# A change to a kernel

A Trainium2 kernel in raw Bass. Each change is traced through the code before it is run; then its result is given, and at the end why.

## The inputs

From the reference program:

~~~python
kernel_name = 'mk_gnn_resnorm_d4_gnn_r64_be6ec7'
~~~

The reference program's inputs, by name, type and shape:

~~~text
x: float32 [50000, 128]
src: int32 [12500]
dst: int32 [12500]
edge_attr_128: float32 [12500, 128]
edge_type_8: int32 [12500]
L0_gnn_W1: float32 [384, 128]
L0_gnn_b1: float32 [128]
L0_gnn_W2: float32 [128, 128]
L0_gnn_b2: float32 [128]
L0_gnn_U1: float32 [256, 128]
L0_gnn_ub1: float32 [128]
L0_gnn_U2: float32 [128, 128]
L0_gnn_ub2: float32 [128]
L0_gnn_gamma: float32 [128]
L0_gnn_beta: float32 [128]
L1_gnn_W: float32 [128, 256]
L1_gnn_b: float32 [128]
L2_gnn_W_rel: float32 [8, 128, 128]
L2_gnn_W_self_w: float32 [128, 128]
L2_gnn_W_self_b: float32 [128]
L3_gnn_W1: float32 [256, 128]
L3_gnn_b1: float32 [128]
L3_gnn_W2: float32 [128, 1]
L3_gnn_b2: float32 [1]
L3_gnn_Wl: float32 [128, 128]
L3_gnn_bl: float32 [128]
~~~

## The kernel

This version passes the check below. Parts that the changes do not touch are left out, as marked.

~~~python
import concourse.bass as bass
from concourse import mybir
from contextlib import ExitStack
F32, BF16, I32, U32 = mybir.dt.float32, mybir.dt.bfloat16, mybir.dt.int32, mybir.dt.uint32
ALU = mybir.AluOpType
ACT = mybir.ActivationFunctionType
N, E, D, R = 50000, 12500, 128, 8
P, T = 125, 4
B = P * T
G = E // B
AW = 132
SINK = B
EPS = 1e-5
TABLES = "natural_log_exp_and_others"
Q = N // G // B
# ... lines 16 to 24 left out
class Banks:
# ... lines 26 to 32 left out
    def free(self, eng, g, k):
        before = max(n for n in range(k - self.K, k) if self.of[n % self.K] == self.of[k])
        if not (isinstance(g, int) and self.K * g + before < 0):
            eng.wait_ge(self.read, self.K * g + before + 1)
def index(ap):
    return bass.IndirectOffsetOnAxis(ap=ap, axis=0)
# ... lines 39 to 42 left out
def allocate(nc, m, ctx, prefix):
    m.spent, m.fresh = m.spent + m.fresh, []
    def sb(name, shape, dt=F32):
        return ctx.enter_context(nc.sbuf_tensor(f"{prefix}_{name}", shape, dt))
# ... lines 47 to 49 left out
    def pool_sem(name):
        return m.ctx.enter_context(nc.semaphore(f"{prefix}_{name}"))
# ... lines 52 to 70 left out
        sb, sem, pool_sem = allocate(nc, m, ctx, "setup")
# ... lines 72 to 147 left out
            pe.wait_ge(raw_in, 48)
            pe.wait_ge(made, 10)
            for i in range(3):
                nc.tensor.transpose(m.pm[0][:, i * D:(i + 1) * D], raw[:, i, :], m.ident[:, :]).then_inc(turned, 1)
class Dedupe:
    def __init__(self, nc, m, sb, sem, lead, width):
# ... lines 154 to 160 stand in the diff
        self.split_part, self.split_done = sem("split_part"), sem("split_done")
        if lead:
            self.early = sb("early", [P, T, P], BF16)
            self.off = sb("off", [P, T])
            self.lidx = [sb(f"lidx{i}", [P, T], U32) for i in range(2)]
            self.early_done, self.cnt_mm = sem("early_done"), sem("cnt_mm")
            self.off_done, self.lidx_done = sem("off_done"), sem("lidx_done")
    def dve_same(self, dve, g, par, ids):
        nc, m = self.nc, self.m
        if self.lead:
            dve.wait_ge(self.lidx_done, g)
# ... lines 172 to 196 stand in the diff
        nc, m = self.nc, self.m
        dve.wait_ge(self.lidx_done, g)
        nc.vector.tensor_tensor(self.off[:, :], m.sink[:, :], self.key[:, :], ALU.subtract).then_inc(self.off_done, 1)
        dve.wait_ge(self.cnt_mm, g + 1)
        dve.wait_ge(self.off_done, 3 * g + 1)
        nc.vector.scalar_tensor_tensor(self.off[:, :], m.pz[0:P, 0:T], 0.5, self.off[:, :], ALU.is_gt,
                                       ALU.mult).then_inc(self.off_done, 1)
        dve.wait_ge(self.off_done, 3 * g + 2)
        nc.vector.tensor_tensor(self.off[:, :], self.off[:, :], self.key[:, :], ALU.add).then_inc(self.off_done, 1)
        dve.wait_ge(self.off_done, 3 * g + 3)
        dve.wait_ge(stored, nth(16, g, par) - 16)
        if not (isinstance(g, int) and g < 2):
# ... lines 209 to 211 left out
    def upper(x):
        return x.bitcast(BF16).rearrange("p t (n h) -> p t n h", h=2)[:, :, :, 1]
    def pool_split(self, pool, g, msg):
        nc = self.nc
        pool.wait_ge(self.sum_mm, g)
        nc.gpsimd.tensor_tensor(self.rest[0][:, :, :], msg, self.upper(msg), ALU.subtract).then_inc(self.split_part, 1)
# ... lines 218 to 224 stand in the diff
        pe.wait_ge(self.sum_copied, 2 * g)
        parts = [self.upper(x) for x in (msg, self.rest[0][:, :, :], self.rest[1][:, :, :])]
        for i in range(T):
# ... lines 228 to 234 stand in the diff
        act.wait_ge(self.sum_mm, g + 1)
        for i in range(2):
            self.nc.scalar.copy(dst[:, 2 * i:2 * i + 2, 0:self.width],
                                self.m.pa[i][0:P, 0:2 * AW].rearrange("p (c n) -> p c n", c=2)[:, :, 0:self.width]
                                ).then_inc(self.sum_copied, 1)
def act_softplus(nc, act, exp_done, n, z, buf, bias):
# ... lines 241 to 247 left out
def edges_mlp(nc, m, a):
    with ExitStack() as ctx:
        sb, sem, pool_sem = allocate(nc, m, ctx, "p0")
# ... lines 251 to 254 left out
        xT = [sb(f"xT{i}", [128, B]) for i in range(7)]
        hid = sb("hid", [128, B])
        dhid = [[sb(f"dhid{i}{q}", [128, B]) for q in range(Q)] for i in range(2)]
        msg = sb("msg", [P, T, AW])
# ... lines 259 to 268 left out
        t_done, t_copied = sem("t_done"), sem("t_copied")
        mm_done, mm_read = sem("mm_done"), sem("mm_read")
        exp_done, ln_done, low_done, prepared = sem("exp_done"), sem("ln_done"), sem("low_done"), sem("prepared")
        sp_began, pool_began = sem("sp_began"), sem("pool_began")
        dd = Dedupe(nc, m, sb, sem, lead=True, width=AW)
        J, K = 7, 10
# ... lines 275 to 283 left out
        def _(sp):
# ... lines 285 to 287 left out
            def load(g, par):
                until(src_in[par], nth(64, g, par) - 64)
                until(dst_in[par], nth(64, g, par) - 64)
                if not (isinstance(g, int) and g < 2):
                    until(dd.same_done, g - 1)
                    until(t_done, J * (g - 1))
# ... lines 294 to 297 left out
                sp.dma_start(dd.krow[par][:, :], a["src"][bass.ds(B * g, B)].partition_broadcast(P)
# ... lines 299 to 303 left out
            def store(g, par, more=True):
# ... lines 305 to 316 left out
                until(dd.lidx_done, g + 1)
                sp.dma_start(m.lead[0][bass.ds(g, 1), :, :].rearrange("g p n -> (g p) n"),
                             dd.lidx[par][:, :].bitcast(I32)).then_inc(lead_stored[par], 16)
# ... lines 320 to 338 left out
        def _(pool):
            clear_spent(pool, m)
            def gather(g, par):
                pool.wait_ge(ids_in[par], nth(48, g, par))
                pool.wait_ge(x_stored[par], nth(16, g, par) - 16)
                if not (isinstance(g, int) and g < 2):
                    pool.wait_ge(t_done, J * (g - 1))
                settled(pool, pool_began)
                for s, got in ((0, src_in), (1, dst_in)):
                    for j in range(T):
                        k = T * s + j
                        pool.indirect_dma_start(out=gx[par][:, k, :], out_offset=None, in_=a["x"][:, :],
                                                in_offset=index(ids[par][:, k:k + 1].bitcast(U32))
                                                ).then_inc(got[par], 16)
            def scatter(g, par):
                pool.wait_ge(dd.lidx_done, g + 1)
                pool.wait_ge(dd.sum_copied, 2 * (g + 1))
                pool.wait_ge(summed, 64 * g)
                settled(pool, pool_began)
                for j in range(T):
                    pool.indirect_dma_start(out=m.table[0][:, :], out_offset=index(dd.lidx[par][:, j:j + 1]),
                                            in_=out[par][:, j, :], in_offset=None, compute_op=ALU.add
                                            ).then_inc(summed, 16)
            def split(g):
                pool.wait_ge(mm_read, K * g + 4 + 1)
                dd.pool_split(pool, g, msg[:, :, :])
            def turn(g, par, more=True):
                split(g)
                if more:
                    gather(g + 2, par)
                scatter(g, par)
# ... lines 370 to 372 left out
            turn(0, 0)
            with pool.Fori(1, G - 2, 2) as g:
                turn(g, 1)
                turn(g + 1, 0)
            turn(G - 2, 1, False)
            turn(G - 1, 0, False)
            pool.wait_ge(summed, 64 * G)
        @block.tensor
        def _(pe):
            def turn(g, par, k, tiles):
                pe.wait_ge(t_copied, J * g + k + 1)
                bank = m.pt[(par * J + k) % 2]
                for j in range(T):
                    last = nc.tensor.transpose(bank[:, j * P:(j + 1) * P], tiles(j), m.ident[0:P, 0:P])
                last.then_inc(t_done, 1)
            def node_hidden(g, k):
                q = NODE[k]
                pe.wait_ge(t_copied, J * g + 3 + q + 3)
                banks.free(pe, g, k)
                nc.tensor.matmul(banks.bank(k)[:, 0:B], m.u1[:, 0, :], xT[3 + q][:, :], start=True,
                                 stop=True).then_inc(mm_done, 1)
            def node_output(g, par, q):
# ... lines 395 to 397 left out
                nc.tensor.matmul(banks.bank(6 + q)[:, 0:B], m.u2[:, :], dhid[par][q][:, :], start=True,
                                 stop=True).then_inc(mm_done, 1)
            def first_turns(g, par):
                pe.wait_ge(src_in[par], nth(64, g, par))
                turn(g, par, 0, lambda j: gx[par][:, j, :])
                pe.wait_ge(dst_in[par], nth(64, g, par))
                turn(g, par, 1, lambda j: gx[par][:, T + j, :])
                pe.wait_ge(ea_in[par], nth(16, g, par))
                turn(g, par, 2, lambda j: ea[par][:, j, :])
                pe.wait_ge(dx_in[par], nth(32, g, par))
                turn(g, par, 3, lambda j: dx[par][:, j, :])
            def step(g, par):
                pe.wait_ge(t_copied, J * g + 2 + 3)
                banks.free(pe, g, 0)
                for c in range(3):
                    last = nc.tensor.matmul(banks.bank(0)[:, 0:B], m.w1[:, c, :], xT[c][:, :], start=(c == 0),
                                            stop=(c == 2))
                last.then_inc(mm_done, 1)
                turn(g, par, 4, lambda j: dx[par][:, T + j, :])
                node_hidden(g, 1)
                turn(g, par, 5, lambda j: dx[par][:, 2 * T + j, :])
# ... lines 419 to 425 stand in the diff
                nc.tensor.matmul(banks.bank(4)[0:P, :], m.ones3[:, 0:P], m.b2row[:, :], start=True, stop=False)
                for j in range(T):
                    last = nc.tensor.matmul(banks.bank(4)[0:P, j * D:(j + 1) * D], hid[:, j * P:(j + 1) * P], m.w2[:, :],
                                            start=False, stop=(j == T - 1))
                last.then_inc(mm_done, 1)
                node_hidden(g, 5)
                if not (isinstance(g, int) and g == G - 1):
# ... lines 433 to 444 stand in the diff
            act.sem_inc(t_copied, 2)
            def copy(g, par, k):
                act.wait_ge(t_done, J * g + k + 1)
                if not (isinstance(g, int) and g == 0):
                    used = 0 if k < 3 else [n for n in NODE if NODE[n] == k - 3][0]
                    act.wait_ge(mm_done, K * (g - 1) + used + 1)
                nc.scalar.copy(xT[k][:, :], m.pt[(par * J + k) % 2][:, 0:B]).then_inc(t_copied, 1)
            def softplus(g, k, buf, bias):
                act.wait_ge(mm_done, K * g + k + 1)
                act_softplus(nc, act, exp_done, 5 * g + HID[k] + 1, banks.bank(k)[:, 0:B], buf, bias
                             ).then_inc(ln_done, 1)
            def sums(g, par):
                if not (isinstance(g, int) and g < 2):
                    act.wait_ge(summed, 64 * (g - 1))
                dd.act_sum(act, g, out[par])
            def step(g, par):
                if not (isinstance(g, int) and g == 0):
                    act.wait_ge(mm_done, K * (g - 1) + 4 + 1)
                softplus(g, 0, hid[:, :], m.b_b1)
                act.wait_ge(h_stored[par], nth(64, g, par) - 64)
                copy(g, par, 4)
                softplus(g, 1, dhid[par][0][:, :], m.b_ub1)
                copy(g, par, 5)
                softplus(g, 2, dhid[par][1][:, :], m.b_ub1)
                copy(g, par, 6)
                if not (isinstance(g, int) and g == 0):
# ... lines 471 to 473 left out
                if not (isinstance(g, int) and g == G - 1):
                    for k in range(4):
                        copy(g + 1, 1 - par, k)
            for k in range(4):
                copy(0, 0, k)
# ... lines 479 to 481 left out
        def _(dve):
            nc.vector.memset(msg[:, :, D:AW], 0.0).then_inc(prepared, 1)
            dve.wait_ge(prepared, 1)
            nc.vector.memset(msg[:, :, D:D + 1], 1.0).then_inc(prepared, 1)
            def finish(g, k, buf, bias):
                dve.wait_ge(ln_done, 5 * g + HID[k] + 1)
                dve_softplus(nc, dve, low_done, 5 * g + HID[k] + 1, banks.bank(k)[:, 0:B], buf, bias
                             ).then_inc(mm_read, 1)
            def step(g, par):
# ... lines 491 to 494 left out
                dve.wait_ge(mm_done, K * g + 5)
                dve.wait_ge(dd.sum_mm, g)
                nc.vector.tensor_copy(msg[:, :, 0:D], banks.bank(4)[0:P, :].rearrange("p (t n) -> p t n", t=T)
                                      ).then_inc(mm_read, 1)
                dve.wait_ge(ids_in[par], nth(48, g, par))
                dd.dve_same(dve, g, par, ids[par][:, 0:T])
                finish(g, 5, dhid[par][3][:, :], m.b_ub1)
                for q in range(Q):
                    if q == 3:
                        dd.dve_lead(dve, g, par, lead_stored[par], summed)
                    dve.wait_ge(mm_done, K * g + 7 + q)
                    nc.vector.bn_stats(m.stats[:, bass.ds(Q * g + q, 1), :].rearrange("p a b -> p (a b)"),
                                       banks.bank(6 + q)[:, 0:B]).then_inc(mm_read, 1)
            each_step(dve, step)
def nodes_mlp(nc, m, a):
    with ExitStack() as ctx:
        sb, sem, pool_sem = allocate(nc, m, ctx, "p1")
# ... lines 512 to 515 left out
        xT = [sb(f"xT{i}", [128, B]) for i in range(4)]
        h1 = [[sb(f"h1{i}{e}", [128, B]) for e in range(2)] for i in range(2)]
        h0 = sb("h0", [128, B])
# ... lines 519 to 526 left out
        t_done, t_copied = sem("t_done"), sem("t_copied")
        mm_done, mm_read = sem("mm_done"), sem("mm_read")
# ... lines 529 to 532 left out
        J, K = 4, 5
# ... lines 534 to 538 left out
        def _(sp):
# ... lines 540 to 542 left out
            def load(g, par):
                if not (isinstance(g, int) and g < 2):
                    until(ga_in[par], nth(128, g, par) - 128)
                    until(t_done, J * (g - 1))
# ... lines 547 to 578 left out
        def _(pool):
            clear_spent(pool, m)
            def step(g, par):
                pool.wait_ge(ids_in[par], nth(32, g, par))
                if not (isinstance(g, int) and g < 2):
                    pool.wait_ge(t_done, J * (g - 1))
                    pool.wait_ge(deg_done, g - 1)
                settled(pool, pool_began)
                for k in range(2 * T):
                    pool.indirect_dma_start(out=ga[par][:, k, :], out_offset=None, in_=m.table[0][:, :],
                                            in_offset=index(ids[par][:, k:k + 1].bitcast(U32))).then_inc(ga_in[par], 16)
# ... lines 590 to 605 left out
        def _(pe):
            def turn(g, k, tiles):
                pe.wait_ge(t_copied, J * g + k + 1)
                for j in range(T):
                    last = nc.tensor.transpose(m.pt[k % 2][:, j * P:(j + 1) * P], tiles(j), m.ident[0:P, 0:P])
                last.then_inc(t_done, 1)
            def hidden(g, k, x, sums=None):
                banks.free(pe, g, k)
                last = nc.tensor.matmul(banks.bank(k)[:, 0:B], m.u1[:, 0, :], xT[x][:, :], start=True, stop=sums is None)
                if sums is not None:
                    last = nc.tensor.matmul(banks.bank(k)[:, 0:B], m.u1[:, 1, :], xT[sums][:, :], start=False, stop=True)
                last.then_inc(mm_done, 1)
            def output(g, k, hid):
# ... lines 619 to 623 left out
                last.then_inc(mm_done, 1)
# ... lines 625 to 633 left out
            def step(g, par):
                pe.wait_ge(xs_in[par], nth(16, g, par))
                turn(g, 0, lambda j: xs[par][:, j, :])
                pe.wait_ge(ga_in[par], nth(128, g, par))
                turn(g, 1, lambda j: ga[par][:, j, 0:D])
                pe.wait_ge(t_copied, J * g + 0 + 3)
                hidden(g, 0, 0)
                turn(g, 2, lambda j: xs[par][:, T + j, :])
                pe.wait_ge(t_copied, J * g + 1 + 3)
                hidden(g, 1, 0, 1)
                turn(g, 3, lambda j: ga[par][:, T + j, 0:D])
                pe.wait_ge(t_copied, J * g + 3 + 3)
                hidden(g, 2, 2, 3)
                if not (isinstance(g, int) and g == 0):
# ... lines 648 to 653 left out
        def _(act):
            nc.scalar.preload_act_table_set(TABLES)
            act.sem_inc(t_copied, 2)
            def copy(g, k):
                act.wait_ge(t_done, J * g + k + 1)
                act.wait_ge(mm_done, K * g)
                nc.scalar.copy(xT[k][:, :], m.pt[k % 2][:, 0:B]).then_inc(t_copied, 1)
            def softplus(g, k, buf):
                act.wait_ge(mm_done, K * g + k + 1)
                act_softplus(nc, act, exp_done, 3 * g + k + 1, banks.bank(k)[:, 0:B], buf, m.b_ub1).then_inc(ln_done, 1)
            def step(g, par):
                copy(g, 0)
                copy(g, 1)
                softplus(g, 0, h0[:, :])
                act.wait_ge(h_stored[par], nth(32, g, par) - 32)
                copy(g, 2)
                softplus(g, 1, h1[par][0][:, :])
                copy(g, 3)
# ... lines 672 to 674 left out
        def _(dve):
            def finish(g, k, buf):
                dve.wait_ge(ln_done, 3 * g + k + 1)
                dve_softplus(nc, dve, low_done, 3 * g + k + 1, banks.bank(k)[:, 0:B], buf, m.b_ub1).then_inc(mm_read, 1)
# ... lines 679 to 682 left out
            def step(g, par):
# ... lines 684 to 688 left out
                if not (isinstance(g, int) and g == 0):
# ... lines 690 to 695 left out
                dve.wait_ge(mm_done, K * g + 4)
                nc.vector.tensor_copy(base[:, :, :], u0).then_inc(mm_read, 1)
                dve.wait_ge(mm_done, K * g + 5)
# ... lines 699 to 705 left out
        sb, sem, pool_sem = allocate(nc, m, ctx, "bn")
# ... lines 707 to 763 left out
def layers(nc, m, a, phase, out):
    plan = dense_plan(phase)
    S = len(plan)
    with ExitStack() as ctx:
        sb, sem, pool_sem = allocate(nc, m, ctx, f"l{phase}")
        ends = [("end", e) for e in range(2)]
        nodes = [("node", s, l) for s in range(S) for l in (3, 2, 1, 0)]
        if S == 2:
            units = [ends[0]] + nodes[0:4] + [ends[1]] + nodes[4:8]
        elif S == 1:
            units = ends + nodes
        else:
            units = ends
        U = len(units)
        def turns_of(u):
# ... lines 779 to 802 stand in the diff
                    if late:
                        order += late.pop(0)
        if late:
            order += late.pop(0)
# ... lines 807 to 815 stand in the diff
        ids = [sb(f"ids{i}", [P, 2 * T], I32) for i in range(2)]
        xs = [sb(f"xs{i}", [P, 2 * T, D]) for i in range(2)]
        xo = [sb(f"xo{i}", [P, 2 * T, D]) for i in range(2)]
        if phase > 1:
            ga = [sb(f"ga{i}", [P, 2 * T, AW]) for i in range(2)]
            factor = sb("factor", [P, 2, 2 * T])
        if phase in (2, 4):
            deg = [sb(f"deg{i}", [P, 2 * T]) for i in range(2)]
        if phase == 1:
            hs = [[sb(f"hs{i}{e}", [128, B]) for e in range(2)] for i in range(2)]
# ... lines 826 to 829 left out
        if phase == 3:
            hid = sb("hid", [128, B])
# ... lines 832 to 834 left out
        xT = {t: sb(f"xT{i}", [128, B]) for i, t in enumerate(jobs)}
        if phase < 4:
            if phase > 1:
                msg = sb("msg", [P, T, AW])
            sums = [sb(f"sums{i}", [P, T, AW]) for i in range(2)]
        rows = [sb(f"rows{i}", [P, 2 * T], I32) for i in range(2)]
        st, mv = sb("st", [P, U, T, 6]), sb("mv", [P, U, T, 2])
        logv, rstd, bias = (sb(x, [P, U, T]) for x in ("logv", "rstd", "bias"))
# ... lines 843 to 848 left out
        nx_in = [sem(f"nx_in{i}") for i in range(2)] if S else None
        n_stored = [sem(f"n_stored{i}") for i in range(2)] if S else None
# ... lines 851 to 853 left out
        t_done, t_copied = sem("t_done"), sem("t_copied")
        mm_done, mm_read = sem("mm_done"), sem("mm_read")
# ... lines 856 to 862 left out
        dd = Dedupe(nc, m, sb, sem, lead=(phase == 2), width=width) if phase < 4 else None
# ... lines 864 to 882 left out
        def message(par):
            return xo[par][:, T:2 * T, :] if phase == 1 else msg[:, :, :]
        def count(seq, item, g):
            return len(seq) * g + seq.index(item) + 1
        def read(item, g):
            return K * g + prods.index(item) + 1 if item in prods else J * g + jobs.index(item) + 3
        def bank_of(item):
            return banks.bank(prods.index(item))
        def nodes_wait(eng, g, par, u):
            p = slot_par(u[1], par)
            if S == 2:
# ... lines 894 to 898 left out
        def _(sp):
# ... lines 900 to 906 left out
            def load(g, par):
                if not (isinstance(g, int) and g < 2):
                    until(mm_read, read(("end", 1), g - 2))
                    if phase < 4:
                        until(dd.same_done, g - 1)
# ... lines 912 to 915 left out
                if phase < 4:
                    keys = a["dst" if phase == 2 else "src"]
                    sp.dma_start(dd.krow[par][:, :], keys[bass.ds(B * g, B)].partition_broadcast(P)
# ... lines 919 to 928 left out
            def load_rows(g, par):
                if phase == 2:
                    return
                if not (isinstance(g, int) and g < 2):
                    until(summed, (128 if phase == 4 else 64) * (g - 1))
                for e in range(2 if phase == 4 else 1):
                    sp.dma_start(rows[par][:, T * e:T * (e + 1)], whole(m.lead[e], g)).then_inc(rows_in[par], 16)
# ... lines 936 to 939 left out
            def store_nodes(g, s, par):
                if phase == 1:
                    at = (g - 2, 1) if s == 0 else (g - 1, 0)
                elif isinstance(g, int) and g < 3:
                    at = {2: ((G - 2, 1), (G - 1, 0), (G - 1, 1)), 3: tuple((G - 3 + i, 2) for i in range(3))}[phase][g]
                else:
                    at = (g - 3, phase)
                until(x_done, count(normed, ("node", s, 3), g))
                if phase > 1 or not (isinstance(g, int) and (g < 1 or (g < 2 and s == 0))):
                    p = slot_par(s, par)
                    sp.dma_start(whole(oq[at[1]], at[0]), flat(m.xb[4][1 - p][:, :, :])).then_inc(n_stored[p], 16)
                else:
                    sp.sem_inc(n_stored[slot_par(s, par)], 16)
            def step(g, par, nodes_next, load_next):
# ... lines 954 to 959 left out
                if S == 2:
# ... lines 961 to 964 left out
                until(x_done, count(normed, ("end", 1), g))
                if phase < 4:
                    sp.dma_start(whole(m.state[phase], g), flat(xo[par][:, :, :])).then_inc(x_stored[par], 16)
                if S:
                    store_nodes(g, S - 1, par)
                    next_nodes(S - 1)
                if phase == 2:
                    until(dd.lidx_done, g + 1)
                    sp.dma_start(whole(m.lead[1], g), dd.lidx[par][:, :].bitcast(I32)).then_inc(lead_stored[par], 16)
                if not (isinstance(g, int) and (g == 0 or g == G - 1)):
                    load_rows(g + 1, 1 - par)
            ahead = 2 if S == 1 else 1
# ... lines 977 to 980 left out
            for g in range(ahead if S else 0):
                for s in range(S):
                    load_nodes(g, s, g % 2)
            def one(g, par):
                nodes_next = ahead if S and g + ahead < G else None
# ... lines 986 to 988 left out
            with sp.Fori(4, G - 3, 2) as g:
                step(g, 0, ahead if S else None, True)
                step(g + 1, 1, ahead if S else None, True)
# ... lines 992 to 998 left out
            for p in range(2 if S else 0):
                sp.wait_ge(n_stored[p], 16 * sum(slot_par(s, g % 2) == p for g in range(G) for s in range(S)))
# ... lines 1001 to 1003 left out
        def _(pool):
            clear_spent(pool, m)
            def gather(g, par, e):
                pool.wait_ge(ids_in[par], nth(IDS, g, par))
                if not (isinstance(g, int) and g < 2):
                    pool.wait_ge(mm_read, read(("end", 1), g - 2))
                settled(pool, pool_began)
                for k in range(T * e, T * e + T):
                    pool.indirect_dma_start(out=ga[par][:, k, :], out_offset=None, in_=m.table[phase - 1][:, :],
                                            in_offset=index(ids[par][:, k:k + 1].bitcast(U32))).then_inc(ga_in[par], 16)
            def scatter(g, par):
                pool.wait_ge(dd.sum_copied, 2 * (g + 1))
                if phase == 2:
                    pool.wait_ge(dd.lidx_done, g + 1)
# ... lines 1018 to 1021 left out
                for j in range(T):
                    at = dd.lidx[par][:, j:j + 1] if phase == 2 else rows[par][:, j:j + 1].bitcast(U32)
                    pool.indirect_dma_start(out=m.table[phase][:, :], out_offset=index(at), in_=sums[par][:, j, :],
                                            in_offset=None, compute_op=ALU.add).then_inc(summed, 16)
            def finals(g, par, e):
                pool.wait_ge(x_done, count(normed, ("end", e), g))
# ... lines 1028 to 1030 left out
                for k in range(T * e, T * e + T):
                    pool.indirect_dma_start(out=out[:, :], out_offset=index(rows[par][:, k:k + 1].bitcast(U32)),
                                            in_=xo[par][:, k, :], in_offset=None, bounds_check=N - 1,
                                            oob_is_err=False).then_inc(summed, 16)
            def split(g, par):
                if phase == 1:
                    pool.wait_ge(x_done, count(normed, ("end", 1), g))
                    dd.pool_split(pool, g, xo[par][:, T:2 * T, :])
                else:
                    pool.wait_ge(msg_done, g + 1)
                    dd.pool_split(pool, g, msg[:, :, :])
            def turn(g, par, more=True):
                if phase == 4:
                    for e in range(2):
                        finals(g - 1, 1 - par, e)
                        if more:
                            gather(g + 2, par, e)
                    return
                split(g - 1, 1 - par)
                scatter(g - 1, 1 - par)
                if phase > 1 and more:
                    gather(g + 2, par, 0)
                    gather(g + 2, par, 1)
# ... lines 1054 to 1057 left out
            turn(1, 1)
            turn(2, 0)
            with pool.Fori(3, G - 2, 2) as g:
                turn(g, 1)
                turn(g + 1, 0)
            turn(G - 2, 1, False)
            turn(G - 1, 0, False)
# ... lines 1065 to 1073 left out
        def _(pe):
            def turn(g, par, job):
                kind, u = job
                if kind == "msg":
                    pe.wait_ge(x_done, count(normed, ("end", u), g))
                    tiles = xo[par][:, T * u:T * (u + 1), :]
                elif kind == "sum":
                    pe.wait_ge(pre_done, g + 1)
                    tiles = ga[par][:, T * u[1]:T * (u[1] + 1), 0:D]
                elif kind == "emb":
                    pe.wait_ge(pre_done, g + 1)
                    tiles = emb[:, T * u[1]:T * (u[1] + 1), :]
                else:
                    if u[0] == "end":
                        pe.wait_ge(xs_in[par], nth(XS, g, par))
                    elif u[1] == 0:
                        if not (isinstance(g, int) and g == 0):
                            pe.wait_ge(x_done, count(normed, ("node", S - 1, u[2] - 1), g - 1))
                    else:
                        pe.wait_ge(x_done, count(normed, ("node", 0, u[2] - 1), g))
                    tiles = x_of(u, par)[0]
                pe.wait_ge(t_copied, J * g + jobs.index(job) + 1)
                bank = m.pt[(par * J + jobs.index(job)) % 2]
                for j in range(T):
                    last = nc.tensor.transpose(bank[:, j * P:(j + 1) * P], tiles[:, j, :], m.ident[0:P, 0:P])
                last.then_inc(t_done, 1)
            def product(g, item):
                banks.free(pe, g, prods.index(item))
                return bank_of(item)
            def y(g, par, u):
                l = layer_of(u)
                if l == 0:
                    if u[0] == "end":
                        pe.wait_ge(xs_in[par], nth(XS, g, par))
                        lhs = hs[par][u[1]]
                    else:
                        nodes_wait(pe, g, par, u)
                        lhs = m.hb[slot_par(u[1], par)]
                    pairs = [(lhs, m.u2s[:, :])]
                else:
                    w = {1: m.l1w[:, 0, :], 2: m.l2w[:, :], 3: m.wl[:, :]}[l]
                    pairs = [(xT[t], m.l1w[:, 1, :] if t[0] == "sum" else w) for t in turns_of(u)]
                    pe.wait_ge(t_copied, read(turns_of(u)[-1], g))
# ... lines 1117 to 1119 left out
                for i, (lhs, w) in enumerate(pairs):
                    for j in range(T):
                        last = nc.tensor.matmul(bank[0:P, j * D:(j + 1) * D], lhs[:, j * P:(j + 1) * P], w,
                                                start=False, stop=(i == len(pairs) - 1 and j == T - 1))
                last.then_inc(mm_done, 1)
            def step(g, par):
# ... lines 1126 to 1137 stand in the diff
                        bank = product(g, ("rel", j, h))
                        nc.tensor.matmul(bank[0:P, :], xT[("msg", 0)][:, j * P:(j + 1) * P],
                                         m.wrel[:, 4 * h:4 * h + 4, :].rearrange("p r n -> p (r n)"),
                                         start=True, stop=True).then_inc(mm_done, 1)
                    elif kind == "z":
                        pe.wait_ge(t_copied, read(("msg", 1), g))
                        bank = product(g, ("z",))
                        for e in range(2):
                            last = nc.tensor.matmul(bank[:, 0:B], m.v1[:, e, :], xT[("msg", e)][:, :], start=(e == 0),
                                                    stop=(e == 1))
                        last.then_inc(mm_done, 1)
                    elif kind == "logit":
                        pe.wait_ge(mm_read, read(("z",), g))
                        pe.wait_ge(gate_arg, g)
                        for j in range(T):
# ... lines 1153 to 1165 stand in the diff
                act.wait_ge(bias_done, U * g + n + 1)
                for j in range(T):
                    last = nc.scalar.activation(o[:, j, :], o[:, j, :], ACT.Identity, bias=bias[:, n, j:j + 1],
                                                scale=rstd[:, n, j:j + 1])
                last.then_inc(x_done, 1)
# ... lines 1171 to 1182 stand in the diff
                        nc.scalar.activation(logv[:, n, :], mv[:, n, :, 1], ACT.Ln, bias=m.eps[0:P, :]).then_inc(log_done, 1)
                        act.wait_ge(log_done, U * g + n + 1)
                        nc.scalar.activation(rstd[:, n, :], logv[:, n, :], ACT.Exp, scale=-0.5).then_inc(rstd_done, 1)
                    elif kind == "norm":
                        norm(g, par, arg[0])
                    elif kind == "last" and not (isinstance(g, int) and g == 0):
                        norm(g - 1, 1 - par, units[-1])
                    elif kind == "logit":
                        act.wait_ge(gate_arg, g + 1)
                        nc.scalar.activation(gate[:, :], gate[:, :], ACT.Exp, scale=-1.0).then_inc(gate_exp, 1)
                    elif kind == "sum" and not (isinstance(g, int) and g == 0):
                        copy_sums(g - 1, 1 - par)
            def copy_sums(g, par):
                if not (isinstance(g, int) and g < 2):
                    act.wait_ge(summed, 64 * (g - 1))
                dd.act_sum(act, g, sums[par])
# ... lines 1199 to 1204 stand in the diff
            if phase < 4:
                copy_sums(G - 1, 0)
        @block.vector
        def _(dve):
            if phase in (2, 3):
                nc.vector.memset(msg[:, :, D:AW], 0.0).then_inc(msg_part, 1)
                dve.wait_ge(msg_part, 1)
            if phase == 2:
                nc.vector.memset(msg[:, :, D:D + 1], 1.0).then_inc(msg_part, 1)
# ... lines 1214 to 1216 left out
            def prepare(g, par):
# ... lines 1218 to 1237 left out
                elif phase == 3:
# ... lines 1239 to 1241 left out
                elif phase == 4:
# ... lines 1243 to 1248 left out
                    dve.wait_ge(t_done, J * g)
# ... lines 1250 to 1257 left out
            def y(g, par, u):
# ... lines 1259 to 1261 left out
                dve.wait_ge(mm_done, count(prods, u, g))
                if u[0] == "end":
                    dve.wait_ge(xs_in[par], nth(XS, g, par))
                    dve.wait_ge(x_stored[par], nth(16, g, par) - 16) if phase < 4 else None
                    if phase == 4 and not (isinstance(g, int) and g < 2):
                        dve.wait_ge(summed, 128 * (g - 1))
                    if phase == 1 and not (isinstance(g, int) and g < 2):
                        dve.wait_ge(dd.sum_mm, g - 1)
                else:
                    if u[2] == 0:
                        nodes_wait(dve, g, par, u)
                    if u[2] == 3:
                        if S == 2:
# ... lines 1275 to 1277 left out
                    else:
                        if u[1] == 0:
                            dve.wait_ge(t_done, J * g)
                        else:
                            dve.wait_ge(t_done, count(jobs, ("x", ("node", 0, u[2] + 1)), g))
# ... lines 1283 to 1291 left out
                        dve.wait_ge(y_part, 2 * g + u[1] + 1)
                    nc.vector.scalar_tensor_tensor(o, bank, 0.0, x, ALU.max, ALU.add).then_inc(mm_read, 1)
            def norm(g, u):
                n = units.index(u)
                dve.wait_ge(rstd_done, U * g + n + 1)
                nc.vector.scalar_tensor_tensor(bias[:, n, :], mv[:, n, :, 0], -1.0, rstd[:, n, :], ALU.mult,
                                               ALU.mult).then_inc(bias_done, 1)
            def step(g, par):
                for kind, *arg in order:
                    if kind == "sum":
                        if phase == 2:
                            dve.wait_ge(ids_in[par], nth(IDS, g, par))
                            nc.vector.tensor_copy(kindf[:, :], kinds[par][:, :]).then_inc(msg_part, 1)
                            dve.wait_ge(msg_part, 5 * g + 3)
                            nc.vector.tensor_tensor(kmask[:, :, :], kindf[:, :].unsqueeze(2).to_broadcast([P, T, R]),
                                                    m.relation[:, :].unsqueeze(1).to_broadcast([P, T, R]),
                                                    ALU.is_equal).then_inc(msg_part, 1)
                            dve.wait_ge(msg_part, 5 * g + 4)
                    elif kind == "same":
                        dve.wait_ge(ids_in[par], nth(IDS, g, par))
                        dd.dve_same(dve, g, par, ids[par][:, T:2 * T] if phase == 2 else ids[par][:, 0:T])
                    elif kind == "lead":
                        if phase == 2:
                            dd.dve_lead(dve, g, par, lead_stored[par], summed)
                    elif kind == "y":
                        y(g, par, arg[0])
                    elif kind == "stat":
                        u, n = arg[0], units.index(arg[0])
# ... lines 1320 to 1324 left out
                        dve.wait_ge(st_done, U * g + n + 1)
# ... lines 1326 to 1329 left out
                    elif kind == "norm":
                        norm(g, arg[0])
                    elif kind == "bias":
                        norm(g, units[-1])
                    elif kind == "prepare" and not (isinstance(g, int) and g == G - 1):
                        dve.wait_ge(mm_read, read(("end", 1), g))
                        prepare(g + 1, 1 - par)
                    elif kind == "rel":
                        j, h = arg
                        item = ("rel", j, h)
                        bank = bank_of(item)[0:P, :].rearrange("p (r n) -> p r n", r=4)
                        dve.wait_ge(mm_done, count(prods, item, g))
# ... lines 1342 to 1349 left out
                        if h == 1:
                            dve.wait_ge(mm_read, read(item, g))
                            if j == 0:
                                dve.wait_ge(dd.sum_mm, g)
                            ins = nc.vector.tensor_reduce(msg[:, j, 0:D], prod[j % 2][:, :, :].rearrange("p r n -> p n r"),
                                                          mybir.AxisListType.X, ALU.add)
                            ins.then_inc(msg_done if j == T - 1 else msg_part, 1)
                    elif kind == "z":
                        bank = bank_of(("z",))[:, 0:B]
                        dve.wait_ge(mm_done, count(prods, ("z",), g))
                        dve.wait_ge(logit_mm, g)
                        nc.vector.tensor_scalar(hid[:, :], bank, m.b_v1, 0.0, ALU.add, ALU.max).then_inc(mm_read, 1)
                    elif kind == "logit":
# ... lines 1363 to 1365 left out
                    elif kind == "weigh":
                        dve.wait_ge(gate_exp, g + 1)
                        dve.wait_ge(dd.sum_mm, g)
# ... lines 1369 to 1372 left out
                        nc.vector.tensor_copy(msg[:, :, D], gate[:, :])
                        dve.wait_ge(x_done, count(normed, ("end", 1), g))
                        for j in range(T):
                            last = nc.vector.tensor_scalar(msg[:, j, 0:D], xo[par][:, T + j, :], gate[:, j:j + 1], None,
# ... lines 1377 to 1380 left out
def drain(nc, m, out):
    with ExitStack() as ctx:
        sb, sem, pool_sem = allocate(nc, m, ctx, "dr")
        units = [(t, l) for t in range(3) for l in range(3, t, -1)]
        xT = [sb(f"xT{i}", [128, B]) for i in range(len(units))]
        st, mv = sb("st", [P, T, 6]), sb("mv", [P, T, 2])
        logv, rstd = sb("logv", [P, T]), sb("rstd", [P, T])
        t_done, t_copied, mm_done, y_done = sem("t_done"), sem("t_copied"), sem("mm_done"), sem("y_done")
# ... lines 1389 to 1396 left out
        def _(sp):
            for n, (t, l) in enumerate(units):
# ... lines 1399 to 1404 left out
        def _(pe):
            for n, (t, l) in enumerate(units):
                bank = m.pt[n % 2]
# ... lines 1408 to 1411 left out
                last.then_inc(t_done, 1)
                pe.wait_ge(t_copied, n + 1)
# ... lines 1414 to 1416 left out
                for j in range(T):
                    last = nc.tensor.matmul(bank[0:P, j * D:(j + 1) * D], xT[n][:, j * P:(j + 1) * P], w, start=False,
                                            stop=(j == T - 1))
                last.then_inc(mm_done, 1)
        @block.scalar
        def _(act):
            nc.scalar.preload_act_table_set(TABLES)
            for n, (t, l) in enumerate(units):
                act.wait_ge(t_done, n + 1)
                nc.scalar.copy(xT[n][:, :], m.pt[n % 2][:, 0:B]).then_inc(t_copied, 1)
# ... lines 1427 to 1431 left out
        def _(dve):
            for n, (t, l) in enumerate(units):
                x, o = x_of(t, l)
                bank = m.pm[n % 2][0:P, :].rearrange("p (t n) -> p t n", t=T)
                dve.wait_ge(mm_done, n + 1)
# ... lines 1437 to 1457 left out
def program(nc, a, out):
# ... lines 1459 to 1461 left out
    with ExitStack() as ctx:
        m.ctx = ctx
        sb, sem, pool_sem = allocate(nc, m, ctx, "all")
# ... lines 1465 to 1467 left out
        m.before = sb("before", [P, P], BF16)
# ... lines 1469 to 1478 left out
        m.hb = [sb(f"hb{i}", [128, B]) for i in range(2)]
# ... lines 1480 to 1483 left out
        m.pt = [ctx.enter_context(nc.psum_tensor(f"pt{i}", [128, 512], F32)) for i in range(2)]
# ... lines 1485 to 1488 left out
        def dram(name, shape, dt=F32):
            return nc.dram_tensor(name, shape, dt, kind=KIND).ap()
        m.table = [dram(f"table{i}", (N + SINK, AW)) for i in range(4)]
        m.state = [dram(f"state{i}", (G, P, 2 * T * D)) for i in range(4)]
        m.hidden = dram("hidden", (Q * G, 128, B))
        m.slot_hidden = dram("slot_hidden", (2 * G, 128, B))
        m.lead = [dram(f"lead{i}", (G, P, T), I32) for i in range(2)]
# ... lines 1496 to 1500 left out
        for phase in (1, 2, 3):
# ... lines 1502 to 1509 left out
def kernel(**inputs):
# ... lines 1511 to 1516 left out
    for name in _INS:
        arr = _np.ascontiguousarray(inputs[name])
        arrays[f"in_{name}"] = arr
        args[name] = nc.dram_tensor(f"in_{name}", arr.shape, _mybir.dt.from_np(arr.dtype), kind="ExternalInput").ap()
    out = nc.dram_tensor("out_0", (N, D), _mybir.dt.float32, kind="ExternalOutput").ap()
# ... lines 1522 to 1524 left out
~~~

## The check

Each version is built for the chip and then run in the instruction-level simulator with its race detector on. The run must end, and the outputs must be finite and agree with the reference within bounds. A version can fail by a data race, a semaphore race, a deadlock, NaN or inf, wrong values, a read of memory that it has not written, or a refusal by the build. The simulator fills memory that was never written with NaN and refuses most reads of bytes that still belong to an earlier tile. The race detector takes semaphore waits and drains, with what follows from them, as order. Queue order serves between TensorE's matmuls and transposes, except in the row-tile case below; on another engine it does not order a compute instruction's write after an earlier compute instruction's read, whatever the distance. It also counts as data races, when nothing orders them, two engines on one PSUM bank and 32-partition quadrant, reads included; two matmuls from different row tiles of one tiling mode into one bank and quadrant; and two Pool instructions in which different Q7 cores both read or both write the same 16 partitions, the cores being counted from each operand's start partition. A wait on an engine's compute instruction covers its earlier compute instructions. Most reads of SBUF or PSUM bytes last written under another tensor's name are refused, padding included.

## Change 1, to the kernel above

~~~diff
--- before.py
+++ after.py
@@ -154,7 +154,7 @@
         self.nc, self.m, self.lead, self.width = nc, m, lead, width
         self.krow = [sb(f"krow{i}", [P, B], I32) for i in range(2)]
         self.key = sb("key", [P, T])
-        self.same = sb("same", [P, T, B], BF16)
+        self.same = [sb(f"same{i}", [P, T, B], BF16) for i in range(2)]
         self.rest = [sb(f"rest{i}", [P, T, width]) for i in range(2)]
         self.key_done, self.same_done = sem("key_done"), sem("same_done")
         self.sum_mm, self.sum_copied = sem("sum_mm"), sem("sum_copied")
@@ -172,25 +172,26 @@
         dve.wait_ge(self.same_done, g)
         nc.vector.tensor_copy(self.key[:, :], ids).then_inc(self.key_done, 1)
         dve.wait_ge(self.key_done, g + 1)
-        dve.wait_ge(self.sum_mm, g)
+        if not (isinstance(g, int) and g < 2):
+            dve.wait_ge(self.sum_mm, g - 1)
         for j in range(T):
-            last = nc.vector.tensor_scalar(self.same[:, j, :], self.krow[par][:, :], self.key[:, j:j + 1], None,
+            last = nc.vector.tensor_scalar(self.same[par][:, j, :], self.krow[par][:, :], self.key[:, j:j + 1], None,
                                            ALU.is_equal)
         last.then_inc(self.same_done, 1)
         if self.lead:
             dve.wait_ge(self.same_done, g + 1)
             dve.wait_ge(self.cnt_mm, g)
             for j in range(T):
-                last = nc.vector.tensor_tensor(self.early[:, j, :], self.same[:, j, j * P:(j + 1) * P],
+                last = nc.vector.tensor_tensor(self.early[:, j, :], self.same[par][:, j, j * P:(j + 1) * P],
                                                m.before[:, :], ALU.mult)
             last.then_inc(self.early_done, 1)
-    def pe_count(self, pe, g):
+    def pe_count(self, pe, g, par):
         nc, m = self.nc, self.m
         pe.wait_ge(self.early_done, g + 1)
         pe.wait_ge(self.lidx_done, g)
         for i in range(T):
             for j in range(i + 1):
-                lhs = self.early[:, i, :] if i == j else self.same[:, j, i * P:(i + 1) * P]
+                lhs = self.early[:, i, :] if i == j else self.same[par][:, j, i * P:(i + 1) * P]
                 last = nc.tensor.matmul(m.pz[0:P, i:i + 1], lhs, m.onesb[0:P, 0:1], start=(j == 0), stop=(j == i))
         last.then_inc(self.cnt_mm, 1)
     def dve_lead(self, dve, g, par, stored, summed):
@@ -218,7 +219,7 @@
         pool.wait_ge(self.split_part, g + 1)
         nc.gpsimd.tensor_tensor(self.rest[1][:, :, :], self.rest[0][:, :, :], self.upper(self.rest[0][:, :, :]),
                                 ALU.subtract).then_inc(self.split_done, 1)
-    def pe_sum(self, pe, g, msg):
+    def pe_sum(self, pe, g, par, msg):
         nc, m, w = self.nc, self.m, self.width
         pe.wait_ge(self.same_done, g + 1)
         pe.wait_ge(self.split_done, g + 1)
@@ -228,7 +229,7 @@
             for j in range(T):
                 for n, x in enumerate(parts):
                     last = nc.tensor.matmul(m.pa[i // 2][0:P, (i % 2) * AW:(i % 2) * AW + w],
-                                            self.same[:, j, i * P:(i + 1) * P], x[:, j, :],
+                                            self.same[par][:, j, i * P:(i + 1) * P], x[:, j, :],
                                             start=(j + n == 0), stop=(j == T - 1 and n == 2))
         last.then_inc(self.sum_mm, 1)
     def act_sum(self, act, g, dst):
@@ -419,7 +420,7 @@
                 node_hidden(g, 2)
                 turn(g, par, 6, lambda j: dx[par][:, 3 * T + j, :])
                 if not (isinstance(g, int) and g == 0):
-                    dd.pe_sum(pe, g - 1, msg[:, :, :])
+                    dd.pe_sum(pe, g - 1, 1 - par, msg[:, :, :])
                 node_hidden(g, 3)
                 pe.wait_ge(mm_read, K * g + 0 + 1)
                 banks.free(pe, g, 4)
@@ -433,12 +434,12 @@
                     first_turns(g + 1, 1 - par)
                 node_output(g, par, 0)
                 node_output(g, par, 1)
-                dd.pe_count(pe, g)
+                dd.pe_count(pe, g, par)
                 node_output(g, par, 2)
                 node_output(g, par, 3)
             first_turns(0, 0)
             each_step(pe, step)
-            dd.pe_sum(pe, G - 1, msg[:, :, :])
+            dd.pe_sum(pe, G - 1, 0, msg[:, :, :])
         @block.scalar
         def _(act):
             nc.scalar.preload_act_table_set(TABLES)
@@ -779,24 +780,27 @@
             if u[0] == "node":
                 return [("x", u)] if u[2] else []
             return {1: [], 2: [("x", u), ("sum", u)], 3: [("x", u)], 4: [("emb", u)]}[phase]
-        order, jobs = [], []
+        order = []
         summing = 3 if S == 2 else 2
         late = {1: [], 2: [[("turn", ("msg", 0))]] + [[("rel", j, h)] for j in range(T) for h in range(2)],
                 3: [[("turn", ("msg", 0)), ("turn", ("msg", 1))], [("z",)], [("logit",)], [("weigh",)]],
                 4: []}[phase]
-        order += [("turn", t) for t in turns_of(units[0])]
-        if S:
-            order += [("last",)]
+        if not S:
+            order += [("turn", t) for t in turns_of(units[0])]
         for n, u in enumerate(units):
             if n + 1 < U:
                 order += [("turn", t) for t in turns_of(units[n + 1])]
+            elif S:
+                order += [("ahead",)]
+            if n == 0 and S:
+                order += [("last",)]
             order += [("y", u)]
             if n:
                 order += [("norm", units[n - 1])]
             order += [("stat", u)]
             if phase < 4:
-                order += {0: [("sum",)], 1: [("same",)]}.get(n - summing, [])
-            if phase > 1 and n == min(U - 1, 3):
+                order += {0: [("same",)], summing: [("sum",)], 3: [("count",)], 4: [("lead",)]}.get(n, [])
+            if phase > 1 and n == 1:
                 order += [("prepare",)]
             if n >= 2:
                 for _ in range(2 if phase == 2 else 1):
@@ -807,9 +811,8 @@
         order += [("bias",)] if S else [("norm", units[-1])]
         for piece in late:
             order += piece
-        order += [("count",), ("lead",)]
-        jobs = [t for kind, *t in order if kind == "turn"]
-        jobs = [t[0] for t in jobs]
+        early = turns_of(units[0]) if S else []
+        jobs = early + [p[1] for p in order if p[0] == "turn"]
         prods = [p[1] if p[0] == "y" else p for p in order if p[0] in ("y", "rel", "z")]
         J, K = max(len(jobs), 1), len(prods)
         normed = units
@@ -1126,12 +1129,15 @@
                 for kind, *arg in order:
                     if kind == "turn":
                         turn(g, par, arg[0])
+                    elif kind == "ahead" and not (isinstance(g, int) and g == G - 1):
+                        for job in early:
+                            turn(g + 1, 1 - par, job)
                     elif kind == "y":
                         y(g, par, arg[0])
                     elif kind == "count" and phase == 2:
-                        dd.pe_count(pe, g)
+                        dd.pe_count(pe, g, par)
                     elif kind == "sum" and not (isinstance(g, int) and g == 0):
-                        dd.pe_sum(pe, g - 1, message(1 - par))
+                        dd.pe_sum(pe, g - 1, 1 - par, message(1 - par))
                     elif kind == "rel":
                         j, h = arg
                         pe.wait_ge(t_copied, read(("msg", 0), g))
@@ -1153,13 +1159,22 @@
                             last = nc.tensor.matmul(m.pz[0:P, j:j + 1], hid[:, j * P:(j + 1) * P], m.v2[:, :],
                                                     start=True, stop=True)
                         last.then_inc(logit_mm, 1)
+            for job in early:
+                turn(0, 0, job)
             each_step(pe, step)
             if phase < 4:
-                dd.pe_sum(pe, G - 1, message(0))
+                dd.pe_sum(pe, G - 1, 0, message(0))
         @block.scalar
         def _(act):
             nc.scalar.preload_act_table_set(TABLES)
             act.sem_inc(t_copied, 2)
+            def copy(g, par, job):
+                k = jobs.index(job)
+                act.wait_ge(t_done, J * g + k + 1)
+                if not (isinstance(g, int) and g == 0):
+                    user = job[1] if job[0] != "msg" else ("z",) if phase == 3 else prods[-1]
+                    act.wait_ge(mm_done, count(prods, user, g - 1))
+                nc.scalar.copy(xT[job][:, :], m.pt[(par * J + k) % 2][:, 0:B]).then_inc(t_copied, 1)
             def norm(g, par, u):
                 n = units.index(u)
                 o = x_of(u, par)[1]
@@ -1171,12 +1186,10 @@
             def step(g, par):
                 for kind, *arg in order:
                     if kind == "turn":
-                        k = jobs.index(arg[0])
-                        act.wait_ge(t_done, J * g + k + 1)
-                        if not (isinstance(g, int) and g == 0):
-                            user = arg[0][1] if arg[0][0] != "msg" else ("z",) if phase == 3 else prods[-1]
-                            act.wait_ge(mm_done, count(prods, user, g - 1))
-                        nc.scalar.copy(xT[arg[0]][:, :], m.pt[(par * J + k) % 2][:, 0:B]).then_inc(t_copied, 1)
+                        copy(g, par, arg[0])
+                    elif kind == "ahead" and not (isinstance(g, int) and g == G - 1):
+                        for job in early:
+                            copy(g + 1, 1 - par, job)
                     elif kind == "stat":
                         n = units.index(arg[0])
                         act.wait_ge(mv_done, U * g + n + 1)
@@ -1199,6 +1212,8 @@
             if phase == 1:
                 for i in range(2):
                     nc.scalar.copy(sums[i][:, :, D:AW], m.zero[0:P, 0:T * (AW - D)].rearrange("p (t n) -> p t n", t=T))
+            for job in early:
+                copy(0, 0, job)
             each_step(act, step)
             if S:
                 norm(G - 1, 0, units[-1])
~~~

### Trace

1. Hunks in order.
- `Dedupe.__init__`: `same` becomes two `[P, T, B]` BF16 buffers, 4 * 500 * 2 = 4000 more bytes per partition.
- `dve_same`: writes and reads `same[par]`; its wait on `sum_mm` goes from `g` to `g - 1`, skipped for integer g < 2.
- `pe_count`, `pe_sum`: take `par` and read `same[par]`.
- `edges_mlp`: calls pass `1 - par`, `par`, and 0 for G - 1.
- `layers` order: first unit's turns move one step ahead (`ahead`), `last` moves, `same` goes to n = 0, and sum, count and lead come from one dict; `prepare` goes to n = 1; `jobs` starts with `early`.
- PE and ACT: handle `ahead`, run a prologue for step 0; ACT gets `copy`.

2. Does `same[par]` in `edges_mlp` keep its parity? G = 12500 / 500 = 25. `each_step` is left out, but the Pool turns show step 0 with par 0, step 1 with par 1 and step 24 with par 0. PE in step 1 calls `dd.pe_sum(pe, 0, 0, ...)`; step 12 (par 0) calls it for 11 with 1; the tail uses 24 with 0. Each matches the buffer that `dve_same` wrote.

3. Is the weaker wait enough to overwrite `same[par]`? DVE in step 2 writes `same[0]`, last read by `pe_sum(0)` and `pe_count(0)`. `dve.wait_ge(self.sum_mm, g - 1)` is `sum_mm >= 1`, which is the end of `pe_sum(0)`. The count is covered because `dve.wait_ge(self.lidx_done, g)` follows `cnt_mm`. In step 12 it is `sum_mm >= 11`, the sum of step 10, also on buffer 0. This closes for `edges_mlp`, and `msg` keeps its own `dve.wait_ge(dd.sum_mm, g)`.

4. New operands: `self.same[par][:, j, :]` has the shape and type of the old operand, and the matmul stationary slice is still `[125, 125]` BF16. Python resolves `par`. Growth is 4000 bytes, and no total can be formed from the printed lines.

5. The `layers` unit lists. `units` has 10 entries for `S == 2`, 6 for `S == 1`, and 2 otherwise. `dense_plan` is left out. `store_nodes` for `phase == 1` distinguishes `s == 0` from the other s, with `at = (g - 2, 1) if s == 0 else (g - 1, 0)`; for phases 2 and 3 it has one place per g. So phase 1 is the one with S = 2, phases 2 and 3 have S = 1, and phase 4 has none.

6. Run the dict for S = 1: `summing` is 2, so the dict is `{0: same, 2: sum, 3: count, 4: lead}`. With U = 6 every n from 0 to 4 occurs, so all four items are placed.

7. Run the dict for S = 2: `summing = 3 if S == 2 else 2` gives 3. The literal is then `{0: [("same",)], 3: [("sum",)], 3: [("count",)], 4: [("lead",)]}`. Is an equal key kept twice? Python keeps the last value for a repeated key and raises nothing. The result for 3 is `[("count",)]`. Phase 1's order gets `same`, `count` and `lead`, and no `sum`. The old expression `.get(n - summing, [])` had keys 0 and 1 and did not collide.

8. What did `sum` drive in phase 1? On PE, `elif kind == "sum" ... dd.pe_sum(pe, g - 1, ...)`; on ACT, `copy_sums(g - 1, 1 - par)`. Does `count` replace it? PE requires `kind == "count" and phase == 2`, so it does nothing in phase 1. `late` is `[]` for phase 1. The only remaining `pe_sum` is after `each_step(pe, step)`, for G - 1, and the only `copy_sums` is likewise in ACT's tail.

9. Semaphores in phase 1.
- DVE step 0: `same` needs no `sum_mm`; `same_done` goes to 1.
- DVE step 1: skipped again by g < 2; `same_done` goes to 2.
- DVE step 2: `dve.wait_ge(self.sum_mm, g - 1)` needs 1. `sum_mm` is incremented only by `last.then_inc(self.sum_mm, 1)` in `pe_sum`, so it is 0 until PE leaves all 25 steps.

10. Can PE leave them without DVE? PE in step 2 issues products that pass `banks.free`, which waits on the DVE's reads, and node turns that wait on `x_done`. That comes from ACT's norm after `bias_done` from DVE. With DVE stopped in step 2 after the first unit, PE stops too. It never reaches the tail `pe_sum`, so `sum_mm` stays 0. The cycle is closed.

11. Pool independently: `turn(1, 1)` does `split(0, 0)`, which passes with `sum_mm >= 0`, then `scatter(0, 0)` with `pool.wait_ge(dd.sum_copied, 2 * (g + 1))`, needing 2. `act_sum` would give it, but ACT has no `sum` item in its steps. Pool also waits for ever. The first `y` wait `dd.sum_mm, g - 1` for `phase == 1` and g >= 2 is a further DVE wait on the same missing count.

12. Could something fail sooner in phase 1? `ahead` has nothing to do there: `turns_of(("end", 0))` is `[]`, so `early` is empty. `jobs` holds only the node turns, in the order in which PE and ACT both walk it, so bank parity stays consistent. `last` moves after the turns for unit 1 on ACT: those turns for `("node", 0, 3)` wait on PE's `x_done` for `("node", 1, 2)` of g - 1, not on the last unit `("node", 1, 0)`, whose norm `last` performs. No cycle arises from that.

13. The `ahead` part in phases 2 and 3: early jobs for g + 1 sit at n = U - 1, and the "sum" turn waits for `pre_done, g + 2`. DVE prepares g + 1 at n = 1 of step g, earlier. ACT's `copy` waits for the user product of step g, `("end", 0)`, issued long before. This closes.

14. Phase 2, `kinds[par]`: DVE copies it into `kindf` at `sum`, n = 2, while `same` now comes at n = 0. The printed waits of `load(g + 2)`, `mm_read` of `("end", 1)` and `dd.same_done`, no longer cover that copy. Whether a left-out line of `load`, or its place in SP's step, orders it cannot be seen. This is a possible race, in a later phase.

15. Weighing: the lost `sum` item in phase 1 is certain on every schedule and comes before phase 2. The build has no reason to object to a repeated key, and `edges_mlp` closes. The forecast is that the run stops in phase 1, with DVE waiting for `sum_mm` to reach 1 in step 2 and Pool waiting for `sum_copied` to reach 2. The possible race on `kinds` ranks behind it.

Verdict before the run: it deadlocks (chance of passing: 3 in 100).

### Result

The version deadlocked.

~~~text
DeadlockException: Deadlock detected!
simulate(): machine quiescent with 12 timeline(s) still parked — deadlock:
  Core 0: DVE waits for PE, PE waits for ACT, ACT waits for DVE.
  The program has branches, so an instruction said to be still to come may never run.
  Core 0: DVE is stuck at I-6050 (TensorTensor, kernel.py:1299): l1_sum_mm (Sem215) is 0 and must be >= 1. PE I-5039 (Matmult, kernel.py:231) would add 1, but comes 313 instructions after I-4629, where PE is stuck.
  Core 0: PE is stuck at I-4629 (RegisterAlu, just before kernel.py:1122): l1_t_copied (Sem193) is 15 and must be >= 16. ACT I-5268 (TensorCopy, kernel.py:1177) adds 1 on each pass of its loop, and ACT is stuck in that loop at I-5281; 17 more instructions would add to it.
  Core 0: ACT is stuck at I-5281 (Activation, kernel.py:1196): l1_mv_done (S
~~~

## Trying a fix

Step 7 found it: key 3 occurs twice when `summing` is 3. Hence DVE waits for `l1_sum_mm` to reach 1, as step 9 counted; PE at `l1_t_copied` 15 and ACT follow; ACT's entry is cut. `sum` must survive beside `count`. The patch also closes step 14's likely `kinds` race.

~~~diff
--- before.py
+++ after.py
@@ -800,5 +800,6 @@
             order += [("stat", u)]
             if phase < 4:
-                order += {0: [("same",)], summing: [("sum",)], 3: [("count",)], 4: [("lead",)]}.get(n, [])
+                order += {0: [("same",)], summing: [("sum",)]}.get(n, [])
+                order += {3: [("count",)], 4: [("lead",)]}.get(n, [])
             if phase > 1 and n == 1:
                 order += [("prepare",)]
@@ -1316,6 +1317,4 @@
                     if kind == "sum":
                         if phase == 2:
-                            dve.wait_ge(ids_in[par], nth(IDS, g, par))
-                            nc.vector.tensor_copy(kindf[:, :], kinds[par][:, :]).then_inc(msg_part, 1)
                             dve.wait_ge(msg_part, 5 * g + 3)
                             nc.vector.tensor_tensor(kmask[:, :, :], kindf[:, :].unsqueeze(2).to_broadcast([P, T, R]),
@@ -1325,4 +1324,6 @@
                     elif kind == "same":
                         dve.wait_ge(ids_in[par], nth(IDS, g, par))
+                        if phase == 2:
+                            nc.vector.tensor_copy(kindf[:, :], kinds[par][:, :]).then_inc(msg_part, 1)
                         dd.dve_same(dve, g, par, ids[par][:, T:2 * T] if phase == 2 else ids[par][:, 0:T])
                     elif kind == "lead":
~~~

Two dicts keep both items at n = 3, so `pe_sum` and `copy_sums` run in every phase 1 step. The `kindf` copy now precedes `same_done`, on which `load` waits, and stays the first `msg_part` increment of its step; the wait for `5 * g + 4` already orders the previous `kmask` read. Space is unchanged. The remaining risk lies in phases 2 and 3, where the earlier `prepare` and `ahead` rest on left-out waits and have not run yet. Chance of passing: 77 in 100.

The patched version passed the check.

The printed code now keeps both `sum` and `count` at n = 3 when S = 2, and the pass bears out that the lost `sum` was what stopped phase 1; the version was not run on a chip. The patch cures the fault and gives up no part of the change. "every phase 1 step" is false: `not (isinstance(g, int) and g == 0)` leaves out step 0. Step 9's count belongs to `dve_same`; the TensorTensor that stuck is in `y`. The move of the `kindf` copy answers a guess at left-out `load` lines: no run had the first part of the patch without it, so whether it was needed stays unproven.

## Why change 1 failed

Python's rule for a dict literal decides the case: of equal keys the later value stays. The old code was protected by constant keys 0 and 1, looked up with `n - summing`, and by `count` and `lead` being appended after the loop.

A chip would hang too, since the lost increments are missing from the program itself. The Trainium skill's "Debugging Trainium Hangs" names unsatisfiable semaphore waits as a cause of hangs.

The trace in hindsight. The forecast was right, by the right cause; step 7 decided it.

Steps 9 and 10 misplace DVE's stop. "DVE stopped in step 2 after the first unit" is false: `("y", u)` precedes `same`, so DVE stops inside the first unit's `y`. Step 11's "a further DVE wait" is in fact the first one met. Step 10 also names `banks.free` and `x_done` for PE; the message shows `t_copied`, with ACT held by `mv_done`.

Step 14 rested on left-out `load` lines, and the run of the failing version never reached phase 2. The patched version lacks that doubt: it copies `kinds[par]` under `same`, before `dve_same`, so `same_done` covers the copy again.

To carry over. When a schedule is built from a dict whose keys include a computed position, evaluate the keys for every configuration and check that each item still appears, since an equal key silently drops an item and the semaphore increments it carries.
